# A change to a kernel

A Trainium2 kernel in Tile for eight cores. Each change is traced through the code before it is run; then its result is given, and at the end why.

## The inputs

From the reference program:

~~~python
kernel_name = 'mk_adj_preln_d4_adj_r2_e67ba2'
~~~

The reference program's inputs, by name, type and shape, before any split over the cores:

~~~text
x: bfloat16 [4096, 128]
adj: bfloat16 [4096, 4096]
L0_gnn_W1: bfloat16 [128, 256]
L0_gnn_b1: bfloat16 [256]
L0_gnn_W2: bfloat16 [256, 128]
L0_gnn_b2: bfloat16 [128]
L1_gnn_beta: bfloat16 [1]
L2_gnn_W: bfloat16 [2, 128, 64]
L2_gnn_a_self: bfloat16 [2, 64]
L2_gnn_a_neigh: bfloat16 [2, 64]
L2_gnn_bias: bfloat16 [128]
L3_gnn_W: bfloat16 [4, 128, 128]
L3_gnn_a_src: bfloat16 [4, 128]
L3_gnn_a_tgt: bfloat16 [4, 128]
~~~

## The kernel

This version passes the check below. Parts that the changes do not touch are left out, as marked.

~~~python
from contextlib import ExitStack
from concourse import mybir
import concourse.bass as bass
import concourse.kernels.custom_comms.mesh as mesh
F32 = mybir.dt.float32
BF = mybir.dt.bfloat16
F16 = mybir.dt.float16
A = mybir.AluOpType
AF = mybir.ActivationFunctionType
X = mybir.AxisListType.X
ET = mybir.EngineType
G = [list(range(8))]
STAGE = 4
THETA0 = 4.8828122e-4
NEG = 1e9
def input_shard_spec():
    s8 = ("core_a", "core_b", "hbm")
    return {"adj": (s8, None), "x": (s8, None)}
def kernel(tc, ins, outs):
    nc = tc.nc
    V, S, T, P = nc.vector, nc.scalar, nc.tensor, nc.gpsimd
    def gather(out, in_):
        mesh.tile_mesh_allgather_device(tc, out, in_, "R p f -> S p R f", replica_groups=G)
    class Fill:
        def __init__(self):
            self.q = []
        def __call__(self, n=1):
            for _ in range(min(n, len(self.q))):
                self.q.pop(0)()
    with ExitStack() as stk:
# ... lines 31 to 36 left out
        R0, R1, R2, R3, R4 = [big.tile([128, 16384], BF, name="R%d" % i) for i in range(5)]
        Lall = gp.tile([128, 8, 512], F16, name="Lall", tag="ga")
# ... lines 39 to 45 left out
        def load(eng, r):
            eng.dma_start(out=adjn[:, r], in_=adjd[:, :, r * 512:(r + 1) * 512])
# ... lines 48 to 51 left out
        b1 = lp.tile([1, 256], BF, name="b1")
        b2 = lp.tile([1, 128], BF, name="b2")
        beta = sb.tile([128, 1], F32, name="beta")
        bias2 = sb.tile([128, 128], F32, name="bias2")
        Wc2 = sb.tile([128, 2, 64], BF, name="Wc2")
        av2 = R2[:, 1024:1280].rearrange("p (k h d) -> p k h d", k=2, h=2)
        W3 = sb.tile([128, 4, 128], BF, name="W3")
        av3 = R2[:, 1280:2304].rearrange("p (k h d) -> p k h d", k=2, h=4)
        idf = sb.tile([128, 128], F32, name="idf")
# ... lines 61 to 67 left out
        ones1 = sb.tile([128, 128], F32, name="ones1")
        V.memset(ones1[:], 1.0)
        epsln = sb.tile([128, 1], F32, name="epsln")
        V.memset(epsln[:], 1e-5)
        bad = sb.tile([128, 4], F32, name="bad")
        epsn = sb.tile([128, 1], F32, name="epsn")
        V.memset(epsn[:], 1e-7)
        idb = sb.tile([128, 128], BF, name="idb")
        id9 = sb.tile([128, 128], BF, name="id9")
        SEL = sb.tile([128, 512], BF, name="SEL")
        SPL = sb.tile([128, 4, 32], BF, name="SPL")
        RB = sb.tile([128, 2, 4, 32], BF, name="RB")
        wa2 = sb.tile([128, 4], F32, name="wa2")
        wa3 = sb.tile([128, 8], F32, name="wa3")
        junk = sb.tile([128, 128], F32, name="junk")
        junka = sb.tile([128, 128], F32, name="junka")
        Xr = sb.tile([128, 4, 128], F32, name="Xr")
        Q = sb.tile([128, 4, 128], F32, name="Q")
        rs = sb.tile([128, 4], F32, name="rs")
        def weights_dot(out, w, a):
            V.tensor_tensor_reduce(out=junk[:, 0:w.shape[-1]], in0=w, in1=a, scale=1.0, scalar=0.0,
                                   op0=A.mult, op1=A.add, accum_out=out)
        def small(name, shape=(128, 4)):
            return wk.tile(list(shape), F32, name=name)
        def dot4(out, in0, in1, scale, bs):
            for b in bs:
                V.tensor_tensor_reduce(out=junk[:], in0=in0(b), in1=in1(b), scale=scale, scalar=0.0,
                                       op0=A.mult, op1=A.add, accum_out=out[:, b:b + 1])
        def stats(src, parts=None):
            st, mv, lv = small("st", (128, 4, 6)), small("mv", (128, 4, 2)), small("lv")
            for b in range(4):
                if parts is None:
                    V.bn_stats(out=st[:, b, :], in_=src[:, b, :])
            for b in range(4):
                V.bn_aggr(out=mv[:, b, :], in_=st[:, b, :] if parts is None else parts[:, b])
            S.activation(out=lv[:], in_=mv[:, :, 1], func=AF.Ln, bias=epsln[:])
            S.activation(out=rs[:], in_=lv[:], func=AF.Exp, scale=-0.5)
            for b in range(4):
                V.tensor_scalar(out=Q[:, b, :], in0=src[:, b, :], scalar1=mv[:, b, 0:1], scalar2=0.0,
                                op0=A.subtract, op1=A.max)
        def sumsq_q(lo):
            ss = small("ssq")
            for b in range(2):
                S.activation(out=junka[:, lo:], in_=Q[:, b + 2, lo:], func=AF.Square, accum_out=ss[:, b + 2:b + 3])
            for b in range(2):
                V.tensor_tensor_reduce(out=junk[:, lo:], in0=Q[:, b, lo:], in1=Q[:, b, lo:], scale=1.0, scalar=0.0,
                                       op0=A.mult, op1=A.add, accum_out=ss[:, b:b + 1])
            return ss
        def split3(dst, src, shape, eng=V):
            r = wk.tile(shape, F32, name="sp%d" % shape[1])
            eng.tensor_copy(out=dst[0], in_=src)
            eng.tensor_tensor(out=r[:], in0=src, in1=dst[0], op=A.subtract)
            eng.tensor_copy(out=dst[1], in_=r[:])
            eng.tensor_tensor(out=dst[2], in0=r[:], in1=dst[1], op=A.subtract)
        def tt(out, a, b, op):
            V.tensor_tensor(out=out[:], in0=a[:], in1=b[:], op=op)
        def log_gain(ss, name, between=None):
            lg, g = small(name + "l"), small(name)
            V.tensor_scalar(out=lg[:], in0=ss[:], scalar1=1e-14, scalar2=None, op0=A.max)
            S.activation(out=lg[:], in_=lg[:], func=AF.Ln)
            S.activation(out=g[:], in_=lg[:], func=AF.Exp, scale=-0.5)
            if between:
                between()
            V.tensor_scalar(out=g[:], in0=g[:], scalar1=THETA0, scalar2=1.0, op0=A.mult, op1=A.max)
            return g
        adjT = R1[:].rearrange("p (c i) -> p c i", i=512)
        EA = R2[:].rearrange("p (b r c q) -> p b r c q", b=4, r=8, c=4)
        mt = R4[:, 0:2048].rearrange("p (b j) -> p b j", b=4)
        amax = sb.tile([128, 4], BF, name="amax")
        T0 = sb.tile([128, 4], F32, name="T0")
        ps0 = l0.enter_context(tc.psum_pool(name="ps0", bufs=1))
        yps = [ps0.tile([128, 2, 128], F32, name="yps%d" % k) for k in range(2)]
        y = lambda b: yps[b // 2][:, b % 2, :]
        lt = l0.enter_context(ExitStack())
        pt0 = lt.enter_context(tc.psum_pool(name="pt0", bufs=5))
        def transposes(r):
            for c2 in (2 * r, 2 * r + 1):
                pt = pt0.tile([128, 2, 512], BF, name="pt", tag="pt")
                for k in range(2):
                    bj = (c2 * 2 + k) % 4
                    for b in range(4):
                        T.transpose(pt[:, k, b * 128:(b + 1) * 128],
                                    adjn[:, r, b, bj::4], idb[:])
                (S.copy if c2 % 2 == 0 or r < 2 else V.tensor_copy)(out=adjT[:, c2 * 2:c2 * 2 + 2, :], in_=pt[:])
        def rowmax(r):
            if r == 1:
                V.tensor_tensor(out=mt[:], in0=adjn[:, 0], in1=adjn[:, 1], op=A.max)
            elif r > 1:
                V.tensor_tensor(out=mt[:], in0=mt[:], in1=adjn[:, r], op=A.max)
        V.tensor_copy(out=idb[:], in_=idf[:])
# ... lines 158 to 161 left out
        wp = pt0.tile([128, 512], F32, name="wp", tag="pt")
# ... lines 163 to 172 left out
        Lf = lp.tile([128, 4, 128], F32, name="Lf")
        L16 = lp.tile([128, 512], F16, name="L16")
# ... lines 175 to 178 left out
        for b in range(2, 4):
            S.activation(out=L16[:, b * 128:(b + 1) * 128], in_=Q[:, b, :], func=AF.Copy, scale=gL[:, b:b + 1])
        inc = cc0.remote_dma_broadcast_einops(Lall[:], L16[:], remote_sem=cc0.sems[0], repeat="R p f -> S p R f")
        hold = lp.tile([1, 4], F16, name="hold")
# ... lines 183 to 196 left out
        def agg(r):
            for bj in range(4):
                c = r * 4 + bj
                for b in range(4):
                    T.matmul(y(b), lhsT=adjT[:, c, b * 128:(b + 1) * 128], rhs=Lall[:, r, bj * 128:(bj + 1) * 128],
                             start=(c == 0 and b % 2 == 0), stop=(c == 31 and b % 2 == 1), skip_group_check=True)
        def exp_adj(k, w=2):
            b, r = divmod(k, 8)
            S.activation(out=EA[:, b, r:r + w].rearrange("p r c q -> p r q c"),
                         in_=adjn[:, r:r + w, b, :].rearrange("p r (q c) -> p r q c", c=4), func=AF.Exp)
        fe = Fill()
        fe.q += [lambda k=k: exp_adj(2 * k) for k in (4, 8, 12, 5, 9, 13, 6, 10, 14, 7, 11, 15)]
        fe.q += [lambda k=k: exp_adj(k, 1) for k in range(8)]
        transposes(0)
        V.tensor_scalar(out=id9[:], in0=idf[:], scalar1=NEG, scalar2=None, op0=A.mult)
        for b in range(4):
            V.tensor_scalar(out=Lf[:, b, :], in0=Q[:, b, :], scalar1=gL[:, b:b + 1], scalar2=None, op0=A.mult)
        tt(LL, g1, g1, A.mult)
        tt(LL, LL, ss0, A.mult)
        V.tensor_copy(out=Xr[:], in_=xb)
# ... lines 217 to 219 left out
        wp = pt0.tile([128, 512], F32, name="wp", tag="pt")
# ... lines 221 to 233 left out
        arow = sb.tile([128, 512], BF, name="arow")
        ps2 = l0.enter_context(tc.psum_pool(name="ps2", bufs=1))
        DT = adjT
        BT = R3[:].rearrange("p (c i) -> p c i", i=512)
        fv, fa, fm, fp = Fill(), Fill(), Fill(), Fill()
        order = [0, 2, 4, 6, 8, 10, 12, 14, 1, 3, 5, 7, 9, 11, 13, 15]
        def diff(q, eng=V):
            sl = slice(q * 2, q * 2 + 2)
            eng.tensor_tensor(out=DT[:, sl], in0=adjT[:, sl], in1=arow[:].unsqueeze(1).to_broadcast([128, 2, 512]),
                            op=A.subtract)
            if q in multiplied:
                fa.q.append(lambda: expd(q))
        def expd(q):
            sl = slice(q * 2, q * 2 + 2)
            S.activation(out=BT[:, sl], in_=DT[:, sl], func=AF.Exp, scale=NEG)
        multiplied = [order[n] for n in (1, 3, 5, 8, 11, 13)]
        added = [order[n] for n in (4, 6, 7, 10, 12, 14)]
        for n in (1, 3, 5, 8, 11, 13):
            fv.q.append(lambda q=order[n]: diff(q))
        for n in (0, 2, 4, 6, 7, 9, 10, 12, 14, 15):
            fp.q.append(lambda q=order[n]: diff(q, P))
        def tree(*ws):
            for w in ws:
                V.tensor_tensor(out=mt[:, :, 0:w], in0=mt[:, :, 0:w], in1=mt[:, :, w:2 * w], op=A.max)
        def row_of_max():
            ap_ = ps2.tile([128, 512], F32, name="ap_", tag="ap")
            for b in range(4):
                T.matmul(ap_[:, b * 128:(b + 1) * 128], lhsT=amax[:, b:b + 1].to_broadcast([128, 128]), rhs=idb[:],
                         start=True, stop=True)
            S.copy(out=arow[:], in_=ap_[:])
        wps = ps2.tile([128, 512], F32, name="wps")
        def warm(n, wps=wps):
            for _ in range(n):
                T.matmul(wps[:], lhsT=idb[:], rhs=SEL[:], start=True, stop=True)
        def misc():
            P.tensor_scalar(out=T0[:], in0=amax[:], scalar1=-1.0, scalar2=1.0, op0=A.mult, op1=A.add)
            P.tensor_scalar(out=T0[:], in0=T0[:], scalar1=-1e9, scalar2=None, op0=A.mult)
        def split_t0(h):
            P.memset(RB[:, h, :, 3 * h:3 * h + 3], 1.0)
            split3([RB[:, h, :, 9 + k] for k in range(3)], T0[:], [128, 4], P)
        fm.q += [lambda k=k, h=h: weights_dot(wa3[:, k * 4 + h:k * 4 + h + 1], W3[:, h, :], av3[:, k, h, :])
                 for k in range(2) for h in range(4)]
        fm.q += [lambda k=k, h=h: weights_dot(wa2[:, k * 2 + h:k * 2 + h + 1], Wc2[:, h, :], av2[:, k, h, :])
                 for k in range(2) for h in range(2)]
        fp.q += [misc] + [lambda h=h: split_t0(h) for h in range(2)]
        YY, YL = small("YY"), small("YL")
        warm(5)
        for k in range(2):
            for b in range(2 - 2 * k, 4 - 2 * k):
                S.activation(out=junka[:], in_=y(b), func=AF.Square, accum_out=YY[:, b:b + 1])
            dot4(YL, y, lambda b: Lf[:, b, :], 2.0, range(2 * k, 2 * k + 2))
        g2 = log_gain(YY, "g2", lambda: tree(256))
        ss3 = small("ss3")
        tt(ss3, g2, YY, A.mult)
# ... lines 288 to 290 left out
        V.tensor_scalar(out=ss3[:], in0=ss3[:], scalar1=1e-14, scalar2=None, op0=A.max)
        l3, rn3, n3, ep, em, f3 = [small(k) for k in ("l3", "rn3", "n3", "ep", "em", "f3")]
        S.activation(out=l3[:], in_=ss3[:], func=AF.Ln)
        S.activation(out=n3[:], in_=l3[:], func=AF.Exp, scale=0.5)
        S.activation(out=ep[:], in_=n3[:], func=AF.Exp)
        S.activation(out=em[:], in_=n3[:], func=AF.Exp, scale=-1.0)
        S.activation(out=rn3[:], in_=l3[:], func=AF.Exp, scale=-0.5)
        Y = lp.tile([128, 4, 128], F32, name="Y")
        for b in range(4):
# ... lines 300 to 302 left out
        V.scalar_tensor_tensor(out=f3[:], in0=f3[:], scalar=0.5, in1=rn3[:], op0=A.mult, op1=A.mult)
        tt(ep, ep, em, A.add)
        for b in range(4):
            if b < 2:
                V.tensor_scalar(out=Y[:, b, :], in0=Y[:, b, :], scalar1=f3[:, b:b + 1], scalar2=None, op0=A.mult)
            else:
                S.activation(out=Y[:, b, :], in_=Y[:, b, :], func=AF.Copy, scale=f3[:, b:b + 1])
        fe(1)
        V.tensor_scalar(out=Y[:, :, 0], in0=ep[:], scalar1=0.5, scalar2=None, op0=A.mult)
        fm(5)
        fT = [lp.tile([128, 512], BF, name="fT%d" % k) for k in range(2)]
        t1 = [lp.tile([128, 2, 512], BF, name="t1%d" % k) for k in range(2)]
        with tc.psum_pool(name="ps1", bufs=1) as ps1:
            warm(12)
            op_ = ps1.tile([128, 512], F32, name="op_")
            w1p = [ps1.tile([128, 512], F32, name="w1p%d" % k) for k in range(2)]
# ... lines 319 to 325 left out
            tp = ps1.tile([128, 4, 128], F32, name="tp")
# ... lines 327 to 350 left out
        def finish(check=None, tail=None):
            ob = [sb.tile([128, 256], BF, name="ob%d" % k) for k in range(2)]
            oall = gp.tile([128, 2, 8, 256], BF, name="oall", tag="ga")
            def collect(tail=None):
                with tc.collective(replica_groups=G, shared_outs=[oall[:, 0], oall[:, 1]], sems=2) as cc:
# ... lines 356 to 358 left out
                    for k in range(2):
                        if not tail:
                            V.tensor_copy(out=ob[k][:], in_=Xr[:, 2 * k:2 * k + 2].rearrange("p b d -> p (b d)"))
                        incs.append(cc.remote_dma_broadcast_einops(oall[:, k], ob[k][:], remote_sem=cc.sems[k],
# ... lines 363 to 371 left out
        X0 = ctx(tc.tile_pool(name="dram", bufs=1, space=bass.MemoryType.DRAM)).tile([128, 512], F32, name="X0")
# ... lines 373 to 386 left out
        rnn = small("rnn")
        S.activation(out=rnn[:], in_=ssn[:], func=AF.Ln, bias=epsn[:])
        S.activation(out=rnn[:], in_=rnn[:], func=AF.Exp, scale=-0.5)
        h1 = lp.tile([128, 4, 130], BF, name="h1")
        V.memset(h1[:, :, 128:130], 1.0)
        tt(rnn, rnn, rs, A.mult)
        xh = lp.tile([128, 4, 128], BF, name="xh")
        for b in range(2):
            V.tensor_scalar(out=xh[:, b, :], in0=Q[:, b, :], scalar1=rnn[:, b:b + 1], scalar2=None, op0=A.mult)
        for b in range(2, 4):
            S.activation(out=xh[:, b, :], in_=Q[:, b, :], func=AF.Copy, scale=rnn[:, b:b + 1])
        for b in range(4):
            S.activation(out=h1[:, b, 0:128], in_=Q[:, b, :], func=AF.Copy, scale=rs[:, b:b + 1])
        xT = lp.tile([128, 512], BF, name="xT")
        xTb = lp.tile([128, 512], BF, name="xTb")
        betc = sb.tile([128, 1], F32, name="betc")
        with tc.psum_pool(name="ps3", bufs=1) as ps3:
            xp = ps3.tile([128, 512], BF, name="xp")
            wps = ps3.tile([128, 512], F32, name="wps1")
# ... lines 406 to 413 left out
        xbuf = gp.tile([128, 2, 8, 256], BF, name="xbuf", tag="ga")
        hbuf = gp.tile([128, 2, 8, 260], BF, name="hbuf", tag="ga")
# ... lines 416 to 425 left out
        V.tensor_reduce(out=bad[:, 0:1], in_=ssn[:], axis=X, op=A.min)
        V.tensor_scalar(out=bad[:, 0:1], in0=bad[:, 0:1], scalar1=1e-2, scalar2=None, op0=A.is_lt)
        V.tensor_scalar(out=bad[:, 1:2], in0=beta[:], scalar1=beta[:], scalar2=400.0, op0=A.mult, op1=A.is_gt)
# ... lines 429 to 431 left out
        PT = R4[:].rearrange("p (c i) -> p c i", i=512)
        rec = small("rec")
        with tc.psum_pool(name="pc", bufs=3) as pc, tc.psum_pool(name="po", bufs=1) as po:
            o1 = [po.tile([128, 2, 130], F32, name="o1%d" % k) for k in range(2)]
            def cosine(n):
                c2 = order[n]
                r, e = divmod(c2, 2)
                cp = pc.tile([128, 2, 512], F32, name="cp")
# ... lines 440 to 443 left out
                if c2 in added:
                    V.scalar_tensor_tensor(out=cp[:], in0=DT[:, sl], scalar=NEG, in1=cp[:], op0=A.mult, op1=A.add)
                elif c2 not in multiplied:
                    for k in range(2):
                        T.matmul(cp[:, k, :], lhsT=id9[:], rhs=DT[:, c2 * 2 + k, :], start=False, stop=True)
                S.activation(out=PT[:, sl], in_=cp[:], func=AF.Exp)
            def product(n):
                c2 = order[n]
                sl = slice(c2 * 2, c2 * 2 + 2)
                if c2 in multiplied:
                    V.tensor_tensor(out=PT[:, sl], in0=PT[:, sl], in1=BT[:, sl], op=A.mult)
                fv(1)
                if n in (1, 4, 7):
                    fa(1)
                fm(1)
            def mix(n):
                c2 = order[n]
                r, e = divmod(c2, 2)
                for k in range(2):
                    for b in range(4):
                        T.matmul(o1[b // 2][:, b % 2, 0:129], lhsT=PT[:, c2 * 2 + k, b * 128:(b + 1) * 128],
                                 rhs=h1a[e][:, r, k * 130:k * 130 + 129], start=(n == 0 and k == 0 and b % 2 == 0),
                                 stop=(n == 15 and k == 1 and b % 2 == 1), skip_group_check=True)
# ... lines 467 to 484 left out
        HH = lp.tile([128, 4, 2, 66], BF, name="HH")
        LP = R4[:, 8192:9216].rearrange("p (r f) -> p r f", r=8)
        RAB = R4[:, 9216:10240].rearrange("p (h f) -> p h f", h=2)
        RCT = R4[:, 10240:11264].rearrange("p (h f) -> p h f", h=2)
# ... lines 489 to 491 left out
        nf = lp.tile([128, 32, 2], F32, name="nf")
        mu, r2 = [lp.tile([128, 2, 4], F32, name=k) for k in ("mu", "r2")]
        P.memset(RC4[:], 0.0)
        o2 = lp.tile([128, 4, 128], F32, name="o2")
        sn = lp.tile([128, 4, 4], F32, name="sn")
        hT = lp.tile([128, 512], F32, name="hT", tag="u")
        hTb, hb = [lp.tile([128, 512], BF, name=k) for k in ("hTb", "hb")]
        def row_side():
            split3([RB[:, :, :, 6 + k] for k in range(3)], sn[:, :, 0:2].rearrange("p b h -> p h b"), [128, 2, 4])
            V.tensor_copy(out=RB4[:], in_=RB[:].rearrange("p h b k -> p (h b) k").unsqueeze(2).to_broadcast(
                [128, 8, 4, 32]))
            V.tensor_scalar(out=RC4[:, :, :, 6:12], in0=RB4[:, :, :, 6:12], scalar1=-1.0, scalar2=None, op0=A.mult)
        with tc.psum_pool(name="ps4", bufs=1) as ps4:
            hp = [ps4.tile([128, 256], F32, name="hp%d" % k) for k in range(2)]
            wps = ps4.tile([128, 512], F32, name="wps4")
# ... lines 507 to 514 left out
            warm(2, wps)
            snp = ps4.tile([128, 4, 4], F32, name="snp")
            for b in range(4):
                T.matmul(snp[:, b, :], lhsT=hT[:, b * 128:(b + 1) * 128], rhs=wa2[:], start=True, stop=True)
            warm(4, wps)
            V.tensor_tensor(out=sn[:], in0=snp[:], in1=rs[:].unsqueeze(2).to_broadcast([128, 4, 4]), op=A.mult)
            nv = SPL[:, :, 0:6].rearrange("p b (h k) -> p b h k", k=3)
            split3([nv[:, :, :, k] for k in range(3)], sn[:, :, 2:4], [128, 4, 2])
            gather(SPLa[:], SPL[:].rearrange("p b k -> p (b k)"))
            hbp = ps4.tile([128, 512], BF, name="hbp")
            for b in range(4):
                T.transpose(hbp[:, b * 128:(b + 1) * 128], hb[:, b * 128:(b + 1) * 128], idb[:])
            S.copy(out=hTb[:], in_=hbp[:])
            hhp = ps4.tile([128, 4, 2, 64], F32, name="hhp")
            for b in range(4):
                T.matmul(hhp[:, b], lhsT=ones1[0:1, :], rhs=bias2[0:1, :], start=(b == 0), stop=False,
                         skip_group_check=True)
            for b in range(4):
                T.matmul(hhp[:, b], lhsT=hTb[:, b * 128:(b + 1) * 128], rhs=Wc2[:], start=False, stop=(b == 3),
                         skip_group_check=True)
            V.memset(HH[:, :, :, 64:66], 1.0)
            warm(2, wps)
            row_side()
            S.copy(out=HH[:, :, :, 0:64], in_=hhp[:])
        HHa = gp.tile([128, 8, 528], BF, name="HHa", tag="ga")
        HHv = HHa[:].rearrange("p r (c h d) -> p r c h d", c=4, h=2)
        av = SPLa[:].rearrange("p r (c k) -> p (r c) k", c=4)[:, :, 0:6].rearrange("p c (h k) -> p c h k", k=3)
        M = R3[:].rearrange("p (c i) -> p c i", i=512)
        with tc.psum_pool(name="pt4", bufs=1) as pt4, tc.psum_pool(name="pz", bufs=3) as pz, \
                tc.psum_pool(name="po2", bufs=1) as po2:
            V.tensor_tensor(out=nf[:], in0=av[:, :, :, 0], in1=av[:, :, :, 1], op=A.add)
            V.tensor_tensor(out=nf[:], in0=nf[:], in1=av[:, :, :, 2], op=A.add)
            lpp = pt4.tile([128, 8, 128], BF, name="lpp", tag="tp")
            for r in (2, 3, 4, 0, 1, 5, 6, 7):
                T.transpose(lpp[:, r, :], SPLa[:, r, :], idb[:])
            S.copy(out=LP[:, 2:5], in_=lpp[:, 2:5])
            wz = pz.tile([128, 2, 512], F32, name="wz", tag="zp")
            warm(2, wz[:, 0])
            def chunk_max(eng, h, c):
                eng.tensor_scalar(out=M[:, c, :], in0=DT[:, c, :], scalar1=NEG, scalar2=nf[:, c, h:h + 1],
                                  op0=A.mult, op1=A.add)
            def fold(w, a, c):
                V.tensor_tensor(out=M[:, a:a + w], in0=M[:, a:a + w], in1=M[:, c:c + w], op=A.max)
            def chunk_max_pe(c2):
                mz = pz.tile([128, 2, 512], F32, name="mz", tag="zp")
                for k in range(2):
                    g, r = (c2 * 2 + k) % 4, c2 // 2
                    T.matmul(mz[:, k, :], lhsT=LP[32 * g:32 * g + 32, r, :], rhs=SEL[32 * g:32 * g + 32, :],
                             start=True, stop=False, tile_position=(32 * g, 0))
                for k in range(2):
                    T.matmul(mz[:, k, :], lhsT=id9[:], rhs=DT[:, c2 * 2 + k, :], start=False, stop=True)
                S.copy(out=M[:, c2 * 2:c2 * 2 + 2, :], in_=mz[:])
            def max_first():
                for c in range(20, 32):
                    chunk_max(P, 0, c)
                    if c == 22:
                        gather(HHa[:], HH[:].rearrange("p b h d -> p (b h d)"))
                for c in range(10):
                    chunk_max(V, 0, c)
                for c2 in range(5, 10):
                    chunk_max_pe(c2)
                S.copy(out=LP[:, 0:2], in_=lpp[:, 0:2])
                S.copy(out=LP[:, 5:8], in_=lpp[:, 5:8])
                for a, q in ((0, 5), (1, 2), (0, 6), (1, 3), (0, 7), (1, 4), (0, 1)):
                    fold(4, 4 * a, 4 * q)
                fold(2, 0, 2)
                fold(1, 0, 1)
            def max_second():
                for c in range(16, 32):
                    chunk_max(P, 1, c)
                for c in (9, 10, 11, 0, 1, 2, 3):
                    chunk_max(V, 1, c)
                fold(4, 4, 8)
                for c in range(12, 16):
                    chunk_max(V, 1, c)
                for a, q in ((0, 3), (4, 4), (0, 5), (4, 6), (0, 7), (0, 1)):
                    fold(4, a, 4 * q)
                fold(2, 0, 2)
                fold(1, 0, 1)
            def row_side_t():
                rbp = pt4.tile([128, 2, 512], BF, name="rbp", tag="tp")
                for h in range(2):
                    for b in range(4):
                        T.transpose(rbp[:, h, b * 128:(b + 1) * 128], RB4[:, h * 4 + b].rearrange("p g k -> p (g k)"), idb[:])
                S.copy(out=RAB[:], in_=rbp[:])
            def max_tail_a(h):
                mp = pt4.tile([128, 4, 128], BF, name="mp", tag="tp")
                for b in range(4):
                    T.transpose(mp[:, b, :], M[:, 0, b * 128:(b + 1) * 128], idb[:])
                if h == 0:
                    for c in (4, 5):
                        chunk_max(V, 1, c)
                V.tensor_reduce(out=mu[:, h, :], in_=mp[:], axis=X, op=A.max)
                V.tensor_scalar(out=RC4[:, h * 4:h * 4 + 4, :, 12], in0=mu[:, h, :].unsqueeze(2).to_broadcast([128, 4, 4]),
                                scalar1=-1.0, scalar2=None, op0=A.mult)
                if h == 0:
                    for c in (6, 7, 8):
                        chunk_max(V, 1, c)
            def max_tail_b(h):
                rcp = pt4.tile([128, 512], BF, name="rcp", tag="tp")
                for b in range(4):
                    T.transpose(rcp[:, b * 128:(b + 1) * 128], RC4[:, h * 4 + b].rearrange("p g k -> p (g k)"), idb[:])
                V.tensor_copy(out=RCT[:, h, :], in_=rcp[:])
            zt = {}
            NDV = 6
            def scores_a(t):
                h, r = divmod(t, 8)
                zs = [pz.tile([128, 2, 512], F32, name="zp", tag="zp") for _ in range(2)]
                if t >= NDV:
                    zs.reverse()
                z = zt[t] = lambda q: zs[q // 2][:, q % 2, :]
                zt[t, 0], zt[t, 1] = zs
                def mask(n):
                    for q in range(n):
                        T.matmul(z(q), lhsT=id9[:], rhs=DT[:, r * 4 + q, :], start=(n == 4), stop=(n == 2))
                def side(R, start, stop):
                    for q in range(4):
                        T.matmul(z(q), lhsT=LP[32 * q:32 * q + 32, r, :], rhs=R[32 * q:32 * q + 32, h, :],
                                 start=start, stop=stop and q >= 2, tile_position=(32 * q, 0))
                if t < NDV:
                    mask(4)
                    side(RAB, False, False)
                else:
                    side(RAB, True, False)
                    side(RCT, False, True)
                    mask(2)
            def scores_c(t):
                h, r = divmod(t, 8)
                z = zt[t]
                src = [zt[t, 0][:], zt[t, 1][:]]
                if t < NDV:
                    for q in range(4):
                        T.matmul(z(q), lhsT=LP[32 * q:32 * q + 32, r, :], rhs=RCT[32 * q:32 * q + 32, h, :],
                                 start=False, stop=True, tile_position=(32 * q, 0))
                else:
                    zm = R3[:, 8192 + t % 2 * 2048:10240 + t % 2 * 2048].bitcast(F32).rearrange("p (c i) -> p c i", c=2)
                    V.scalar_tensor_tensor(out=zm, in0=DT[:, r * 4 + 2:r * 4 + 4, :], scalar=NEG, in1=src[1],
                                           op0=A.mult, op1=A.add)
                    src[1] = zm
                for k in range(2):
                    S.activation(out=PT[:, r % 4 * 4 + 2 * k:r % 4 * 4 + 2 * k + 2], in_=src[k], func=AF.Exp)
            def context(t):
                h, r = divmod(t, 8)
                if r == 0:
                    oo[h] = po2.tile([128, 4, 66], F32, name="oo") if h == 0 else \
                        pt4.tile([128, 4, 66], F32, name="oo1", tag="tp")
                for q in range(4):
                    c = r * 4 + q
                    for b in range(4):
                        T.matmul(oo[h][:, b, 0:65], lhsT=PT[:, c % 16, b * 128:(b + 1) * 128], rhs=HHv[:, r, q, h, 0:65],
                                 start=(c == 0 and b == 0), stop=(c == 31 and b == 3), skip_group_check=True)
            oo = {}
            e2 = lp.tile([128, 4, 128], F32, name="e2", tag="u")
            def norm2(h, oo):
                hs = slice(h * 64, h * 64 + 64)
                V.reciprocal(out=r2[:, h, :], in_=oo[:, :, 64])
                V.tensor_tensor(out=o2[:, :, hs], in0=oo[:, :, 0:64],
                                in1=r2[:, h, :].unsqueeze(2).to_broadcast([128, 4, 64]), op=A.mult)
                V.tensor_scalar(out=e2[:, :, hs], in0=o2[:, :, hs], scalar1=0.0, scalar2=None, op0=A.min)
            st3 = lp.tile([128, 4, 2, 6], F32, name="st3")
            fd = Fill()
            def elu2(h):
                hs = slice(h * 64, h * 64 + 64)
                S.activation(out=e2[:, :, hs], in_=e2[:, :, hs], func=AF.Exp)
                V.scalar_tensor_tensor(out=o2[:, :, hs], in0=o2[:, :, hs], scalar=0.0, in1=Xr[:, :, hs],
                                       op0=A.max, op1=A.add)
                fd.q.append(lambda: V.tensor_tensor(out=Xr[:, :, hs], in0=e2[:, :, hs], in1=o2[:, :, hs], op=A.add))
                fd.q += [lambda b=b: V.bn_stats(out=st3[:, b, h, :], in_=Xr[:, b, hs]) for b in range(4)]
            max_first()
            row_side_t()
            scores_a(0)
            fe(5)
            wz = pz.tile([128, 2, 512], F32, name="wz", tag="zp")
            warm(5, wz[:, 0])
            max_tail_a(0)
            warm(4, wz[:, 0])
            max_tail_b(0)
            warm(2, wz[:, 0])
            max_second()
            V.tensor_scalar(out=Xr[:], in0=Xr[:], scalar1=-1.0, scalar2=None, op0=A.add)
            scores_c(0)
            for t in range(16):
                if t == 6:
                    max_tail_a(1)
                if t < 15:
                    scores_a(t + 1)
                    scores_c(t + 1)
                    if t == 6:
                        max_tail_b(1)
                if t == 14:
                    wz = pz.tile([128, 2, 512], F32, name="wz", tag="zp")
                    warm(3, wz[:, 0])
                context(t)
                if t >= 14:
                    warm(3, wz[:, 0])
                if t == 7:
                    norm2(0, oo[0])
                fd(2)
                if t == 9:
                    elu2(0)
            norm2(1, oo[1])
            elu2(1)
            fe(3)
            fd(9)
            stats(Xr, st3)
        if STAGE == 3:
            return finish()
        l2.close()
        lp = ctx(tc.sbuf_pool(name="l3", bufs=1))
        EAn = R2[:].rearrange("p (b j) -> p b j", b=4)
        Fn = [R0[:, 0:8192], R0[:, 8192:16384], R3[:, 0:8192]]
        Fn = [f.rearrange("p (b j) -> p b j", b=4) for f in Fn]
        FT = [R1[:, 0:8192], R1[:, 8192:16384], R4[:, 0:8192], R4[:, 8192:16384]]
        FT = [f.rearrange("p (c i) -> p c i", i=512) for f in FT]
        h3a = R3[:, 8192:12288].rearrange("p (r f) -> p r f", r=8)
        Gt = [R3[:, 12288 + 2048 * k:14336 + 2048 * k].rearrange("p (c d) -> p c d", d=128) for k in range(2)]
        hT3 = lp.tile([128, 512], F32, name="hT3", tag="acc")
        h3b = lp.tile([128, 512], BF, name="h3b")
        an = lp.tile([128, 4, 8], F32, name="an")
        am = lp.tile([32, 1], F32, name="am")
        agl = lp.tile([128, 18], F32, name="agl")
        agh = lp.tile([128, 8, 18], F32, name="agh")
        Ag = lp.tile([128, 4], F32, name="Ag")
        wA, u2, cn = [lp.tile([128, 4, 4], F32, name=k) for k in ("wA", "u2", "cn")]
        cr4 = lp.tile([4, 128], BF, name="cr4")
        g4 = lp.tile([4, 8, 128], BF, name="g4", tag="ok")
        cnb = lp.tile([128, 4, 4], BF, name="cnb")
        cbb = lp.tile([128, 4, 512], BF, name="cbb", tag="cbb")
        crows = {}
        def crow_gather(h):
            crows[h] = gp.tile([128, 8, 512], BF, name="crow", tag="ga")
            gather(crows[h][:], cbb[:, h, :])
        with tc.psum_pool(name="ps5", bufs=1) as ps5:
            hp = [ps5.tile([128, 256], F32, name="hp%d" % k) for k in range(2)]
            wps = ps5.tile([128, 512], F32, name="wps5")
            warm(9, wps)
            V.tensor_copy(out=agl[:, 16:18], in_=bad[:, 0:2])
            for b in range(4):
                T.transpose(hp[b // 2][:, b % 2 * 128:b % 2 * 128 + 128], Q[:, b, :], idf[:])
                P.tensor_scalar(out=h3b[:, b * 128:(b + 1) * 128], in0=Q[:, b, :], scalar1=rs[:, b:b + 1], scalar2=None,
                                op0=A.mult)
            V.tensor_copy(out=hT3[:, 0:256], in_=hp[0][:])
            S.copy(out=hT3[:, 256:512], in_=hp[1][:])
            warm(1, wps)
            fe(3)
            anp = ps5.tile([128, 4, 8], F32, name="anp")
            for b in range(4):
                T.matmul(anp[:, b, :], lhsT=hT3[:, b * 128:(b + 1) * 128], rhs=wa3[:], start=True, stop=True)
            V.tensor_tensor(out=an[:], in0=anp[:], in1=rs[:].unsqueeze(2).to_broadcast([128, 4, 8]), op=A.mult)
            warm(2, wps)
            atp = ps5.tile([32, 128], F32, name="atp")
            T.transpose(atp[:], an[:].rearrange("p b h -> p (b h)"), idf[:])
            warm(1, wps)
            V.tensor_reduce(out=am[:], in_=atp[:], axis=X, op=A.max)
            agp = ps5.tile([128, 4, 8], F32, name="agp")
# ... lines 770 to 777 left out
            V.tensor_scalar(out=cn[:], in0=cn[:], scalar1=0.0, scalar2=None, op0=A.max)
            S.activation(out=cnb[:], in_=cn[:], func=AF.Exp, scale=-0.8)
            V.tensor_tensor(out=wA[:], in0=an[:, :, 0:4], in1=Ag[:].unsqueeze(1).to_broadcast([128, 4, 4]), op=A.subtract)
            S.activation(out=u2[:], in_=wA[:], func=AF.Exp, scale=0.2)
            S.activation(out=wA[:], in_=wA[:], func=AF.Exp, scale=0.8)
            crp = ps5.tile([4, 128], BF, name="crp", tag="bp", bufs=2)
            T.transpose(crp[:], cnb[:, :, 0], idb[:])
            V.tensor_copy(out=cr4[:], in_=crp[:])
            def own_factors(h, bp):
                for b in range(4):
                    T.matmul(bp[:, b * 128:(b + 1) * 128], lhsT=cnb[:, b, h:h + 1].to_broadcast([128, 128]), rhs=idb[:],
                             start=True, stop=True)
                S.copy(out=cbb[:, h, :], in_=bp[:])
            warm(2, wps)
            own_factors(1, ps5.tile([128, 512], F32, name="bp", tag="bp", bufs=2))
            for h in range(2):
                crows[h] = gp.tile([128, 8, 512], BF, name="crow", tag="ga")
# ... lines 795 to 800 left out
        acc = lp.tile([128, 512], F32, name="acc")
        UT = lp.tile([128, 512], BF, name="UT")
        ve0 = lp.tile([128, 512], F32, name="ve0")
        lnq = lp.tile([128, 1], F32, name="lnq")
        V.memset(lnq[:], -1.3862943611198906)
        dl = lp.tile([128, 8, 16], F32, name="dl")
        rd = lp.tile([128, 8, 16], F32, name="rd")
# ... lines 808 to 812 left out
        def weights_max(s, b, lo=0, hi=2048):
            h, j0 = s // 2, (s % 2) * 2048
            cr = crows[h][:].rearrange("p r c -> p (r c)")
            V.tensor_scalar(out=Fn[s % 3][:, b, lo:hi], in0=cr[:, j0 + lo:j0 + hi], scalar1=wA[:, b, h:h + 1],
                            scalar2=u2[:, b, h:h + 1], op0=A.max, op1=A.mult)
        def weights_mul(s, b, lo=0, hi=2048, eng=None):
            f, j0 = Fn[s % 3][:, b, lo:hi], (s % 2) * 2048
            (eng or V).tensor_tensor(out=f, in0=f, in1=EAn[:, b, j0 + lo:j0 + hi], op=A.mult)
        def flip(s, c):
            fp = pf.tile([128, 512], BF, name="fp", tag="fp")
            for b in range(4):
                T.transpose(fp[:, b * 128:(b + 1) * 128], Fn[s % 3][:, b, c * 128:(c + 1) * 128], idb[:])
            return fp
        def unload(s, c, fp, dve):
            out, ac = FT[s % 4][:, c, :], dl[:, s, c:c + 1]
            if dve:
                V.tensor_scalar(out=out, in0=fp[:], scalar1=1.0, scalar2=0.0, op0=A.mult, op1=A.add, accum_out=ac)
            else:
                S.activation(out=out, in_=fp[:], func=AF.Copy, accum_out=ac)
        das = {}
        def den_send(s):
            das[s] = lp.tile([128, 8, 16], F32, name="da", tag="da", bufs=2)
            gather(das[s][:], dl[:, s, :])
        def den_recv(s):
            V.tensor_reduce(out=rd[:, s, :], in_=das[s][:].rearrange("p r c -> p c r"), axis=X, op=A.add)
            V.reciprocal(out=rd[:, s, :], in_=rd[:, s, :])
        def scale_pool(s):
            c0 = (s % 2) * 16
            for k in (0, 8):
                P.tensor_tensor(out=Gt[s % 2][:, k:k + 8], in0=h3v[:, c0 + k:c0 + k + 8, :],
                                in1=rd[:, s, k:k + 8].unsqueeze(2).to_broadcast([128, 8, 128]), op=A.mult)
        def scale_dve(s):
            c0 = (s % 2) * 16
            for c in range(16):
                V.tensor_scalar(out=Gt[s % 2][:, c, :], in0=h3v[:, c0 + c, :], scalar1=rd[:, s, c:c + 1], scalar2=None,
                                op0=A.mult)
        def sum_u(s, c):
            if s % 2 == 0 and c == 0:
                ups[s // 2] = pu.tile([128, 512], F32, name="up", tag="up", bufs=2)
            T.matmul(ups[s // 2][:], lhsT=Gt[s % 2][:, c, :], rhs=FT[s % 4][:, c, :],
                     start=(s % 2 == 0 and c == 0), stop=(s % 2 == 1 and c == 15))
        def vals_a(h):
            S.copy(out=UT[:], in_=ups[h][:])
        def vals_b(h):
            vst[h] = pu.tile([128, 512], F32, name="vp", tag="vp")
            for b in range(4):
                T.matmul(vst[h][:, b * 128:(b + 1) * 128], lhsT=idb[:], rhs=h3b[:, b * 128:(b + 1) * 128],
                         start=(b == 0), stop=False, skip_group_check=True)
            for b in range(4):
                T.matmul(vst[h][:, b * 128:(b + 1) * 128], lhsT=UT[:, b * 128:(b + 1) * 128], rhs=W3[:, h, :],
                         start=False, stop=True, skip_group_check=True)
        def vals_c(h):
            if h == 0:
                V.tensor_scalar(out=acc[:], in0=vst[h][:], scalar1=0.0, scalar2=None, op0=A.max)
            else:
                V.scalar_tensor_tensor(out=acc[:], in0=vst[h][:], scalar=0.0, in1=acc[:], op0=A.max, op1=A.add)
        ves = {}
        def vals_d(h):
            if h == 1:
                ve12 = lp.tile([128, 2, 512], F32, name="ve12", tag="cbb")
                ves[1], ves[2] = ve12[:, 0], ve12[:, 1]
            e = ve0[:] if h == 0 else ves[h]
            ves[h] = e
            S.activation(out=e, in_=vst[h][:], func=AF.Relu, scale=-1.0)
            S.activation(out=e, in_=e, func=AF.Exp, scale=-1.0)
        for r in range(8):
            rp = pu.tile([128, 512], F32, name="rp", tag="up", bufs=2)
# ... lines 880 to 892 left out
        LAG = 10
        for s in range(8):
            n = s + 1
            hv = s // 2 - 1 if s % 2 == 1 and s >= 3 else None
            pm = 0 if n == 8 else 2
            pool = [lambda b=b: weights_mul(n, b, 1024, 2048, P) for b in range(pm)]
            todo = []
            if s >= 2:
                todo += [(1, lambda: (den_recv(s - 1), scale_pool(s - 1)))]
            if n < 8:
                todo += [(0, lambda: weights_max(n, 0)), (0, lambda: weights_max(n, 1))]
                todo += [(1, lambda: (weights_max(n, 2), [f() for f in pool]))]
                if s in (1, 3):
                    todo += [(1, lambda: crow_gather(s // 2 + 2))]
                todo += [(2 if s else 7, lambda: weights_mul(n, 0, 0, 1024)),
                         (3 if s else 8, lambda: weights_mul(n, 1, 0, 1024)),
                         (4 if s else 9, lambda: weights_max(n, 3)),
                         (7 if s else 12, lambda: weights_mul(n, 2, 0, 1024 if pm == 3 else 2048)),
                         (8 if s else 14, lambda: weights_mul(n, 3))]
            if s == 0:
                todo = [(0, lambda: (weights_max(1, 0), pool[0](), weights_max(1, 1), pool[1](),
                                     [weights_mul(1, b, 0, 1024) for b in range(2)],
                                     [weights_max(1, b) for b in (2, 3)],
                                     [weights_mul(1, b, 0, 1024) for b in (2, 3)]))]
            dve = {0: (14, 15), 1: (6, 11), 3: (5, 9, 12), 5: (5, 9, 12), 7: (1, 3, 5, 7, 9, 11, 13)}.get(s, (5, 11))
            todo.sort(key=lambda t: t[0])
            if s == 1:
                for h in (2, 3):
                    own_factors(h, pu.tile([128, 512], F32, name="bp", tag="vp"))
            for c in range(16):
# ... lines 923 to 925 left out
                if c >= LAG and 1 <= s < 7:
                    sum_u(s - 1, c - LAG)
                if hv is not None and c == 12:
                    vals_b(hv)
                while todo and todo[0][0] <= c:
                    todo.pop(0)[1]()
                unload(s, c, fp, c in dve)
                if hv is not None and c == 9:
                    vals_a(hv)
                if hv is not None and c == 15:
                    vals_c(hv)
                    vals_d(hv)
# ... lines 938 to 946 left out
        V.tensor_scalar(out=Xf, in0=Xf, scalar1=4.0, scalar2=-4.0, op0=A.mult, op1=A.add)
# ... lines 948 to 953 left out
        V.tensor_tensor(out=Xf, in0=Xf, in1=ves[2], op=A.add)
        V.tensor_reduce(out=bad[:, 0:1], in_=agh[:, :, 16:18], axis=mybir.AxisListType.XY, op=A.add)
        ok = lp.tile([128, 8, 16], F32, name="ok", tag="ok")
        V.tensor_scalar(out=ok[:], in0=rd[:], scalar1=1e-20, scalar2=None, op0=A.is_ge)
        V.scalar_tensor_tensor(out=ok[:], in0=rd[:], scalar=1e20, in1=ok[:], op0=A.is_le, op1=A.mult,
                               accum_out=bad[:, 1:2])
        V.scalar_tensor_tensor(out=bad[:, 2:3], in0=bad[:, 1:2], scalar=127.5, in1=bad[:, 0:1], op0=A.is_lt, op1=A.add)
        badp = pu.tile([1, 1], F32, name="badp", tag="up", bufs=2)
        T.matmul(badp[:], lhsT=bad[:, 2:3], rhs=ones1[:, 0:1], start=True, stop=True)
        flag = lp.tile([1, 1], mybir.dt.int32, name="flag")
        V.tensor_copy(out=flag[:], in_=badp[:])
        fl = nc.values_load(flag[0:1, 0:1], min_val=0, max_val=1 << 20)
        def tail(ob):
            vp = [pf.tile([128, 256], F32, name="vp%d" % k, tag="fp") for k in range(2)]
# ... lines 968 to 976 left out
            for k in range(2):
                S.activation(out=ve0[:, hs[k]], in_=vp[k][:], func=AF.Relu, scale=-1.0)
                S.activation(out=ve0[:, hs[k]], in_=ve0[:, hs[k]], func=AF.Exp, scale=-1.0, bias=lnq[:])
                V.scalar_tensor_tensor(out=Xf[:, hs[k]], in0=vp[k][:], scalar=0.0, in1=Xf[:, hs[k]],
                                       op0=A.max, op1=A.add)
                V.scalar_tensor_tensor(out=ob[k][:], in0=Xf[:, hs[k]], scalar=0.25, in1=ve0[:, hs[k]],
                                       op0=A.mult, op1=A.add)
        def safe_path():
# ... lines 985 to 987 left out
            def alloc(n):
                cur[0] += n
                return f4[:, cur[0] - n:cur[0]]
# ... lines 991 to 1005 left out
            with tc.psum_pool(name="sf", bufs=1) as sf:
                def pa():
                    return sf.tile([128, 512], F32, name="pa", tag="pa", bufs=2)
                for c in range(32):
                    tb = sf.tile([128, 512], BF, name="tb")
                    for b in range(4):
                        T.transpose(tb[:, b * 128:(b + 1) * 128], adjn[:, c // 4, b, c % 4::4], idb[:])
                    S.copy(out=adjT[:, c, :], in_=tb[:])
                def row_of(dst, src):
                    p_ = pa()
                    for b in range(4):
                        V.tensor_copy(out=mb[:, 0:128], in_=src[:, b:b + 1].to_broadcast([128, 128]))
                        T.transpose(p_[:, b * 128:(b + 1) * 128], mb[:, 0:128], idf[:])
                    V.tensor_copy(out=dst, in_=p_[:])
                def norm():
                    stats(Xr)
                    V.tensor_tensor(out=hn, in0=Q[:], in1=rs[:].unsqueeze(2).to_broadcast([128, 4, 128]), op=A.mult)
                    p_ = pa()
                    for b in range(4):
                        T.transpose(p_[:, b * 128:(b + 1) * 128], hn[:, b, :], idf[:])
                    V.tensor_copy(out=hT, in_=p_[:])
                def row_attn(term, rhs, w):
                    def scores(r):
                        term(r, z4[0])
                        V.tensor_scalar(out=z4[1], in0=adjT[:, 4 * r:4 * r + 4], scalar1=-1.0, scalar2=1.0,
                                        op0=A.mult, op1=A.add)
                        V.scalar_tensor_tensor(out=z4[0], in0=z4[1], scalar=-1e9, in1=z4[0], op0=A.mult, op1=A.add)
                    for r in range(8):
# ... lines 1034 to 1036 left out
                        if r:
                            V.tensor_tensor(out=M, in0=M, in1=z4[0][:, 0], op=A.max)
                        else:
                            V.tensor_copy(out=M, in_=z4[0][:, 0])
                    p_ = pa()
# ... lines 1042 to 1045 left out
                    oo = [sf.tile([128, 2, 130], F32, name="oo%d" % k) for k in range(2)]
# ... lines 1047 to 1066 left out
                S.activation(out=ss[:], in_=ss[:], func=AF.Ln)
                S.activation(out=nn[:, 0:4], in_=ss[:], func=AF.Exp, scale=0.5)
                row_of(srow, nn[:, 0:4])
                gather(hTa, hT)
# ... lines 1071 to 1076 left out
                def term1(r, z):
                    for q in range(4):
                        p_ = pa()
                        T.matmul(p_[:], lhsT=hTa[:, r, q * 128:(q + 1) * 128], rhs=hT, start=True, stop=True)
                        V.tensor_scalar(out=mb, in0=srow, scalar1=ncs[:, r, q:q + 1], scalar2=1e-7, op0=A.mult, op1=A.add)
                        V.reciprocal(out=mb, in_=mb)
                        V.scalar_tensor_tensor(out=z[:, q], in0=p_[:], scalar=beta[:], in1=mb, op0=A.mult, op1=A.mult)
                row_attn(term1, lambda r, q: g1v[:, r].rearrange("p (c d) -> p c d", c=4)[:, q, 0:129], 129)
                V.tensor_tensor(out=Xr[:], in0=Xr[:], in1=o, op=A.add)
                norm()
# ... lines 1087 to 1102 left out
                for h in range(2):
                    V.tensor_copy(out=nn[:, 0:4], in_=snv[:, :, h])
                    row_of(srow, nn[:, 0:4])
                    def term2(r, z):
                        for q in range(4):
                            V.tensor_scalar(out=z[:, q], in0=srow, scalar1=ncs[:, r, q * 4 + 2 + h:q * 4 + 3 + h],
                                            scalar2=None, op0=A.add)
                    row_attn(term2, lambda r, q: g2v[:, r].rearrange("p (c h d) -> p c h d", c=4, h=2)[:, q, h, 0:65], 65)
                    hs = slice(h * 64, h * 64 + 64)
                    V.tensor_tensor(out=o[:, :, 0:64], in0=o[:, :, 0:64],
# ... lines 1113 to 1132 left out
                mx, cm, ds = [lp.tile([128, 32], F32, name=k, tag="sf" + k) for k in ("mx", "cm", "ds")]
# ... lines 1134 to 1138 left out
                    def scores3(r):
                        for q in range(4):
                            V.tensor_scalar(out=z4[0][:, q], in0=srow, scalar1=ncs[:, r, q * 4 + h:q * 4 + h + 1],
                                            scalar2=None, op0=A.add)
                        V.scalar_tensor_tensor(out=z4[0], in0=z4[0], scalar=0.2, in1=z4[0], op0=A.mult, op1=A.max)
                        V.tensor_tensor(out=z4[0], in0=z4[0], in1=adjT[:, 4 * r:4 * r + 4], op=A.add)
# ... lines 1145 to 1177 left out
        def check(collect):
            l3p.close()
            with tc.If(fl > 0):
                safe_path()
                collect()
        finish(check, tail)
~~~

## The check

Each version is built for the chip and then run in the instruction-level simulator with its race detector on. The run must end, and the outputs must be finite and agree with the reference within bounds. A version can fail by a data race, a semaphore race, a deadlock, NaN or inf, wrong values, a read of memory that it has not written, or a refusal by the build. The simulator fills memory that was never written with NaN and refuses most reads of bytes that still belong to an earlier tile. Tile gives a tile its slot at its first write; tiles of one tag take their slots in the order in which the code first writes them, while other ready work may be reordered; a deadlock over slots is found when the kernel is built.

## Change 1, to the kernel above

~~~diff
--- before.py
+++ after.py
@@ -579,18 +579,15 @@
                     fold(4, 4 * a, 4 * q)
                 fold(2, 0, 2)
                 fold(1, 0, 1)
+            fs, fc = Fill(), Fill()
             def max_second():
                 for c in range(16, 32):
                     chunk_max(P, 1, c)
-                for c in (9, 10, 11, 0, 1, 2, 3):
-                    chunk_max(V, 1, c)
-                fold(4, 4, 8)
-                for c in range(12, 16):
-                    chunk_max(V, 1, c)
-                for a, q in ((0, 3), (4, 4), (0, 5), (4, 6), (0, 7), (0, 1)):
-                    fold(4, a, 4 * q)
-                fold(2, 0, 2)
-                fold(1, 0, 1)
+                fs.q += [lambda c=c: chunk_max(V, 1, c) for c in (9, 10, 11, 0, 1, 2, 3)]
+                fs.q += [lambda a=a, q=q: fold(4, a, 4 * q) for a, q in ((4, 2), (4, 4), (0, 5), (4, 6), (0, 3), (4, 7), (0, 1))]
+                fs.q += [lambda: fold(2, 0, 2), lambda: fold(1, 0, 1)]
+                fc.q += [lambda c=c: S.activation(out=M[:, c, :], in_=DT[:, c, :], func=AF.Identity, scale=NEG,
+                                                  bias=nf[:, c, 1:2]) for c in range(12, 16)]
             def row_side_t():
                 rbp = pt4.tile([128, 2, 512], BF, name="rbp", tag="tp")
                 for h in range(2):
@@ -616,11 +613,11 @@
                     T.transpose(rcp[:, b * 128:(b + 1) * 128], RC4[:, h * 4 + b].rearrange("p g k -> p (g k)"), idb[:])
                 V.tensor_copy(out=RCT[:, h, :], in_=rcp[:])
             zt = {}
-            NDV = 6
+            by_dve = (1, 3, 5) + tuple(range(6, 16))
             def scores_a(t):
                 h, r = divmod(t, 8)
                 zs = [pz.tile([128, 2, 512], F32, name="zp", tag="zp") for _ in range(2)]
-                if t >= NDV:
+                if t in by_dve:
                     zs.reverse()
                 z = zt[t] = lambda q: zs[q // 2][:, q % 2, :]
                 zt[t, 0], zt[t, 1] = zs
@@ -631,7 +628,7 @@
                     for q in range(4):
                         T.matmul(z(q), lhsT=LP[32 * q:32 * q + 32, r, :], rhs=R[32 * q:32 * q + 32, h, :],
                                  start=start, stop=stop and q >= 2, tile_position=(32 * q, 0))
-                if t < NDV:
+                if t not in by_dve:
                     mask(4)
                     side(RAB, False, False)
                 else:
@@ -642,10 +639,13 @@
                 h, r = divmod(t, 8)
                 z = zt[t]
                 src = [zt[t, 0][:], zt[t, 1][:]]
-                if t < NDV:
+                if t not in by_dve:
                     for q in range(4):
                         T.matmul(z(q), lhsT=LP[32 * q:32 * q + 32, r, :], rhs=RCT[32 * q:32 * q + 32, h, :],
                                  start=False, stop=True, tile_position=(32 * q, 0))
+                elif t < 6:
+                    V.scalar_tensor_tensor(out=src[1], in0=DT[:, r * 4 + 2:r * 4 + 4, :], scalar=NEG, in1=src[1],
+                                           op0=A.mult, op1=A.add)
                 else:
                     zm = R3[:, 8192 + t % 2 * 2048:10240 + t % 2 * 2048].bitcast(F32).rearrange("p (c i) -> p c i", c=2)
                     V.scalar_tensor_tensor(out=zm, in0=DT[:, r * 4 + 2:r * 4 + 4, :], scalar=NEG, in1=src[1],
@@ -691,6 +691,7 @@
             max_tail_b(0)
             warm(2, wz[:, 0])
             max_second()
+            fs(7)
             V.tensor_scalar(out=Xr[:], in0=Xr[:], scalar1=-1.0, scalar2=None, op0=A.add)
             scores_c(0)
             for t in range(16):
@@ -699,6 +700,8 @@
                 if t < 15:
                     scores_a(t + 1)
                     scores_c(t + 1)
+                    fc(1)
+                    fs((1, 2, 1, 2, 1, 9)[t] if t < 6 else 0)
                     if t == 6:
                         max_tail_b(1)
                 if t == 14:
~~~

### Trace

1. The diff, hunk by hunk.
- `max_second`: its Vector work becomes closures in two new `Fill` queues. `fs` gets 7 `chunk_max`, 7 `fold(4, …)`, `fold(2,0,2)` and `fold(1,0,1)`. `fc` gets four ScalarE `AF.Identity` writes of `M[:, 12..15]`. The buffers are M (R3), DT (R1) and `nf`.
- `NDV = 6` becomes `by_dve = (1, 3, 5, 6..15)`. `scores_a` tests it for the reversal of `zs` (tag "zp", 3 slots of two banks) and for the matmul order.
- `scores_c` tests `by_dve` too. For t = 1, 3, 5 the Vector add is written in place to PSUM `src[1]`.
- After `max_second()` comes `fs(7)`.
- In the loop, after `scores_c(t + 1)`, come `fc(1)` and `fs((1, 2, 1, 2, 1, 9)[t] if t < 6 else 0)`.

2. Are all queued items drained, and before M[:, 0] is read for head 1? `fs` holds 7 + 7 + 2 = 16 entries. `fs(7)` drains chunks 9, 10, 11, 0, 1, 2, 3. The loop then issues:
- t=0: fold(4,4,8).
- t=1: fold(4,4,16) and fold(4,0,20).
- t=2: fold(4,4,24).
- t=3: fold(4,0,12) and fold(4,4,28).
- t=4: fold(4,0,4).
- t=5: the count 9 meets `min(n, len(self.q))` and drains the last two.

`max_tail_a(1)` is emitted at the top of t=6, when the queue is empty and M[:, 0] is the full reduction.

3. Does the new fold list still cover every chunk? Blocks 8–11, 16–19, 24–27 and 28–31 go into 4–7, while 20–23 and 12–15 go into 0–3. Then 4–7 goes into 0–3, followed by 2 and 1. That is all 32 chunks once each. The 28–31 block now goes into 4–7 rather than 0–3, and it does so at t=3, ahead of the merge at t=4.

4. Who writes each chunk with head 1 before it is folded? Chunks 4 to 8 come from `max_tail_a(0)`, emitted before `max_second`. Chunks 9–11 and 0–3 come from `fs(7)`. Chunks 16–31 come from GpSimd in `max_second`. Chunks 12–15 come from `fc`: `fc(1)` at t=0 writes 12, t=1 writes 13, t=2 writes 14, t=3 writes 15. At t=3 `fc(1)` stands in front of `fs(2)`, whose first entry is fold(4,0,12). So chunk 15 is traced as a write before that read, and Tile makes the ScalarE-to-Vector wait. From t=4 on `fc` is empty and `min(1, 0)` does nothing.

5. Can a late fold read R3 bytes that `zm` has overwritten? `zm` lies at R3[:, 8192 + t%2·2048 : …], which is chunks 16–19 for even t and 20–23 for odd t. Its first use is `scores_c(6)`, emitted in iteration 5, before the `fs(9)` of that iteration. The entries left then are fold(2,0,2) and fold(1,0,1), touching chunks 0–3 only. Chunks 16–23 were folded in iteration 1. `scores_c(7)` comes in iteration 6. The write-after-read is traced in the right order, so no head-1 maximum is lost.

6. Does t = 1, 3 or 5 touch `zm`? The new `elif t < 6` takes `out=src[1]` instead, so t = 1, 3 and 5 write nothing to R3.

7. Is that in-place operation legal? `in0` is DT[:, r*4+2 : r*4+4, :], bf16 in SBUF, [128, 2, 512]. `in1` is the PSUM tile, fp32, and `out` is the same tile at the same addresses. The Trainium skill's PSUM page allows VectorE one tensor input from PSUM and requires a 4-byte dtype for writes there; both hold. Input and output coincide exactly and PSUM cannot enter the 2-port modes. No later matmul accumulates onto this tile, so the written bits do not matter to it.

8. Are the accumulation groups at t=1 right? `side(RAB, True, False)` starts z(0)..z(3), one bank each. `side(RCT, False, True)` adds, with stop for q = 2, 3. `mask(2)` adds q = 0, 1 with `start=(n == 4)` false and `stop=(n == 2)` true. The mask for q = 2, 3 comes from the Vector add. After `zs.reverse()`, z(q) and `zt[t, 0], zt[t, 1] = zs` use the same list, so `src[1]` is z(2), z(3). Each mask half is added exactly once. For t = 0, 2, 4 the mask starts all four and `scores_c` adds RCT with stop.

9. Is RCT written before `scores_a(1)` reads it? This is a moved read: earlier, t=1 read RCT in `scores_c`. `max_tail_b(0)` writes RCT[:, 0] before the loop, and `scores_a(1)` is emitted in iteration 0. `scores_a(0)`, emitted before `max_tail_b(0)`, is not in `by_dve` and reads only RAB. t=3 and t=5 are still head 0. RCT[:, 1] is written at t=6 by `max_tail_b(1)`, and its first reader `scores_a(8)` is in iteration 7.

10. Can the three "zp" slots deadlock with the alternating order? `scores_a(0)` takes two and `wz` the third. At t=1 the first write needs the slot of `wz`, whose last matmuls precede it. The second needs one z0 tile freed by an exp of `scores_c(0)`, emitted earlier. `scores_a(2)` needs the other z0 slot and one tile of t=1. The latter is freed by exp(1), which waits at most on the Vector add of t=1, emitted before. The same pattern holds at 3 to 6. Every awaited instruction is earlier in the code, so no cycle forms.

11. Do the new ScalarE and Vector entries close a loop between engines? `fc` for chunk 15 follows exp(4) in the ScalarE order. Exp(4) waits on PE work of t=4, which needs slots freed by exps, and it stands behind exp(3), which waits on the add of t=3. That add precedes fold(4,0,12) on Vector, so Vector is never asked to wait on something behind it. Among other engines, the folds at t=1 and t=2 wait only on GpSimd chunks whose inputs DT and `nf` are ready.

12. Is the `AF.Identity` write legal and equal in value? The skill gives func(scale·in + bias), with an immediate scale and a [128,1] bias. `nf[:, c, 1:2]` is [128, 1] fp32, written before `max_first`. The result is DT·(-1·-1e9 form kept as `scale=NEG`) + nf, the same as `chunk_max` with `scalar1=NEG` and the column `h:h + 1` for h=1. The output is bf16 in SBUF. Identity is listed with the 1-ulp functions, and the skill puts cheap fillers in every set.

13. A correction to the wording in step 12: the scale is simply `NEG`, 1e9, in both forms. Rounding may differ by fused against separate operations, but where DT is 0 both give nf.

14. Are the names and closures sound? Loop variables are bound as defaults (`c=c`, `a=a, q=q`); `fs` and `fc` exist before `max_second` is called. The tuple index is guarded by `t < 6`. Neither printed use of `NDV` remains.

15. Weighing: no fault was found. The riskiest new access is the deferred read of M chunks 16–23 against `zm`; it closes with `fs((1, 2, 1, 2, 1, 9)[t] …)`, which issues both folds at t=1, before `scores_c(6)` in iteration 5. Next is chunk 15 from ScalarE, closed by `fc(1)` standing above `fs` at t=3. The forecast is a pass.

Verdict before the run: it passes the check (chance of passing: 89 in 100).

### Result

The version passed the check.

## Why change 1 passed

A near version produced NaN or inf:

~~~text
concourse.bass_interp.WorkerFailure: Worker process crashed during simulation: 1 (exit code 1), 2 (exit code 1), 3 (exit code 1), 4 (exit code 1), 5 (exit code 1), 6 (exit code 1), 7 (exit code 1), 8 (exit code 1)
Worker 1 raised bass_rust.NonfiniteError: dt.float32@R3_114_set+5120:[[8192, 128], [1, 1024]]_acted has 4 nonfinite elements, 0.0030517578125%
(The other workers' errors are in this exception's `raised`, and on stderr.)
~~~

From that version to this one:

~~~diff
--- before.py
+++ after.py
@@ -585,5 +585,5 @@
                     chunk_max(P, 1, c)
                 fs.q += [lambda c=c: chunk_max(V, 1, c) for c in (9, 10, 11, 0, 1, 2, 3)]
-                fs.q += [lambda a=a, q=q: fold(4, a, 4 * q) for a, q in ((4, 2), (0, 3), (4, 4), (0, 5), (4, 6), (0, 7), (0, 1))]
+                fs.q += [lambda a=a, q=q: fold(4, a, 4 * q) for a, q in ((4, 2), (4, 4), (0, 5), (4, 6), (0, 3), (4, 7), (0, 1))]
                 fs.q += [lambda: fold(2, 0, 2), lambda: fold(1, 0, 1)]
                 fc.q += [lambda c=c: S.activation(out=M[:, c, :], in_=DT[:, c, :], func=AF.Identity, scale=NEG,
~~~

The weakest point is M[:, 12..15] for head 1. Its writes moved to ScalarE, one per trip through `fc(1)`: chunk 12 at t=0, 13 at t=1, 14 at t=2, 15 at t=3. The read `fold(4, 0, 12)` sits in the other queue. With counts (1, 2, 1, 2, 1, 9), the order `(4, 2), (4, 4), (0, 5), (4, 6), (0, 3), …` issues it at t=3, after `fc(1)` has written chunk 15.

The near version had `(0, 3)` second, so it ran at t=1, with only 12 and 13 written. Tile keeps the order in which the code issues conflicting accesses, so the fold took chunks 14 and 15 as `max_first` left them: head-0 values. Those bytes are written, so the run met no unwritten read, only a wrong head-1 row maximum.

The message fits. fp32 offset 5120 in R3 is bf16 10240, the `zm` of odd t, and 4 elements are 0.0030517578125% of 128 × 1024. At t=11 that `zm` holds exactly chunks 14 and 15, whose maxima were missing, so `AF.Exp` likely overflowed there; the message names no t. The deciding rule, from the code: a chunk's `fc` write must be issued before the fold that reads it.

On a chip. No chip run of this version is shown, and a pass in the simulator leaves that open.

The trace in hindsight. The forecast was right. Step 4 decided it: it counts `fc` trip by trip and sets chunk 15 at t=3 in front of `fold(4,0,12)`, the very order that the near version lacked. Step 14 is false where it says "Neither printed use of `NDV` remains": besides the definition there were three uses, one `t >= NDV` and two `t < NDV`; all are gone, so its conclusion stands. Step 12's "DT·(-1·-1e9 form kept as `scale=NEG`)" is wrong and step 13 corrects it to 1e9. The recounted fold list, drain counts and `zm` chunks agree with the code. The result settles the question over in-place PSUM adds for the build and the simulator only.

To carry over. When producers and a consumer are moved into separate queues drained by per-trip counts, tabulate by trip which element each queue has issued, and check that the last producer is issued before the consumer; stale bytes that the same tile has written raise no read error.
